# A change to a kernel

A Trainium2 kernel in raw Bass. Each change is traced through the code before it is run; then its result is given, and at the end why.

## The inputs

From the reference program:

~~~python
kernel_name = 'mk_vit_tower_cls_d2_tok_img256_r4_a3536b'
~~~

The reference program's inputs, by name, type and shape:

~~~text
x: float32 [32, 64, 64, 1]
cls_tok: float32 [1, 1, 64]
L0_tok_p_w: float32 [32, 3]
L0_tok_p_b: float32 [32]
L0_tok_fw: float32 [4, 2, 32, 32, 12, 12, 2]
L0_tok_w1_w: float32 [4, 32, 32]
L0_tok_w1_b: float32 [4, 32]
L0_tok_w2_w: float32 [4, 32, 32]
L0_tok_w2_b: float32 [4, 32]
L0_tok_q1_w: float32 [4, 32]
L0_tok_q1_b: float32 [4]
L0_tok_q2_w: float32 [1, 4]
L0_tok_q2_b: float32 [1]
L0_attn_Wq_comp: float32 [64, 64]
L0_attn_Wkv_comp: float32 [64, 64]
L0_attn_Wqc: float32 [64, 48]
L0_attn_Wqr: float32 [64, 16]
L0_attn_Wkc: float32 [64, 48]
L0_attn_Wkr: float32 [64, 16]
L0_attn_Wv: float32 [64, 64]
L0_ffn_attention_mask: float32 [8, 1, 1, 1024]
L0_ffn_wr: float32 [64, 1]
L0_ffn_br: float32 [1]
L0_ffn_w1: float32 [64, 256]
L0_ffn_b1: float32 [256]
L0_ffn_w2: float32 [256, 64]
L0_ffn_b2: float32 [64]
L1_ffn_Wq_pk: float32 [64, 512]
L1_ffn_pk_keys: float32 [2, 64, 8, 32]
L1_ffn_Wq: float32 [64, 512]
L1_ffn_keys_table: float32 [32768, 64]
L1_ffn_values_table: float32 [32768, 64]
L1_ffn_Wo: float32 [512, 64]
~~~

## The kernel

This version passes the check below. Parts that the changes do not touch are left out, as marked.

~~~python
from contextlib import ExitStack
import numpy as np
import concourse.bass as bass
from concourse import mybir
F32 = mybir.dt.float32
U32 = mybir.dt.uint32
BF16 = mybir.dt.bfloat16
ALU = mybir.AluOpType
ACT = mybir.ActivationFunctionType
AX = mybir.AxisListType
B = 32
S = 64
CH = 32
LAYERS = 4
KY = 12
# ... lines 16 to 18 left out
PAIRS = B // 2
CHUNKS = 4
PPC = PAIRS // CHUNKS
BPC = B // CHUNKS
OG = CH // 4
YH = 2
KYP = KY // 2
MODES = KYP * KX
N = BPC * S
CONSTS = {}
def _part(name, array):
    CONSTS[name] = np.asarray(array, np.float64)
def _tables():
    kx = np.array(list(range(KX // 2)) + list(range(S - KX // 2, S)))
    ky = np.arange(KY)
    px = np.arange(S)
    ax = 2 * np.pi * np.outer(kx, px) / S
    ay = 2 * np.pi * np.outer(ky, px) / S
    _part("ident", np.eye(128))
    ixr, ixi = np.zeros((128, 128)), np.zeros((128, 128))
    for b in range(2):
        r, c = slice(24 * b, 24 * b + 24), slice(64 * b, 64 * b + 64)
        ixr[r, c], ixi[r, c] = np.cos(ax), np.sin(ax)
        r = slice(64 + 24 * b, 64 + 24 * b + 24)
        ixr[r, c], ixi[r, c] = -np.sin(ax), np.cos(ax)
    _part("inv_x_re", ixr)
    _part("inv_x_im", ixi)
# ... lines 46 to 55 stand in the diff
        _part(f"fwd_y{h}", fwd)
    _part("fwd_y_in", np.concatenate([np.cos(ay).T, -np.sin(ay).T], 1) / S)
    cos, sin = np.zeros((128, 64)), np.zeros((128, 64))
    for b in range(2):
        cos[64 * b:64 * b + 64, 32 * b:32 * b + 24] = np.cos(ax).T
        sin[64 * b:64 * b + 64, 32 * b:32 * b + 24] = np.sin(ax).T
    _part("fwd_x_cos", cos)
    _part("fwd_x_sin", sin)
    _part("fwd_x_nsin", -sin)
    _part("eye32", np.tile(np.eye(32), (4, 1)))
    grid = np.linspace(0.0, 1.0, S).astype(np.float32)
    for h in range(YH):
        m = np.zeros((67, 32))
        m[32 * h:32 * h + 32] = np.eye(32)
        m[64:66] = 1.0
        m[66] = grid[32 * h:32 * h + 32]
        _part(f"base{h}", m)
    sign = np.ones((128, 1))
    sign[32:64] = sign[96:128] = -1.0
    _part("sign", sign)
    sel = np.zeros((24, KYP, 2, 2))
# ... lines 77 to 83 left out
    fy = np.exp(-1j * ay) / S
# ... lines 85 to 88 left out
    k = np.zeros((2, 2, 3, KYP, KX))
# ... lines 90 to 95 left out
COL = {}
# ... lines 97 to 101 left out
def const_table():
    t = np.zeros((128, CONST_COLS), np.float32)
# ... lines 104 to 110 left out
def wait_for(m, eng, sem, value):
    eng.wait_ge(sem, value)
    if not isinstance(value, int):
        eng.sem_inc(m["waits"], 1)
def spectrum_of_input(nc, io, m):
    with ExitStack() as ctx:
        def sb(name, shape):
            return ctx.enter_context(nc.sbuf_tensor(name, shape, F32))
        def sem(name):
            return ctx.enter_context(nc.semaphore(name))
        cst = m["const"]
        xin = sb("xin", [67, B * S])
        w2raw = sb("w2raw", [CH, LAYERS, CH])
        w2wide = sb("w2wide", [CH, LAYERS, CH, 32])
        q1t = sb("q1t", [CH + 1, NQ])
        lift = sb("lift", [CH + 1, 67])
        b2all = sb("b2all", [CH, LAYERS])
        b2sum = sb("b2sum", [CH, 1])
        head_in = sb("head_in", [67, NQ])
        base = sb("base", [67, YH, NQ, 32])
        lift_x = sb("lift_x", [24, CH])
        lift_c = sb("lift_c", [12, CH])
        pick_x = sb("pick_x", [24, KYP, 4, CH])
        pick_c = sb("pick_c", [12, 4, CH])
        a0 = sb("a0", [24, B * S])
        a0t = sb("a0t", [128, PAIRS, 2, KY])
        x0 = sb("x0", [64, PAIRS, 2, KY])
# ... lines 138 to 143 left out
        taken = sem("prep_bank_taken")
# ... lines 145 to 147 left out
        with nc.Block() as block:
            @block.sync
            def _(sp):
# ... lines 151 to 170 left out
            def _(pool):
                nc.gpsimd.memset(m["mix1"][:, :, :], 0.0)
                nc.gpsimd.memset(m["inv_in"][:, :, :, :], 0.0)
                nc.gpsimd.memset(m["mix2"][:, :, :], 0.0).then_inc(zeroed, 1)
                pool.wait_ge(loads, 16 * SMALL)
                pool.wait_ge(m["weights_in"], 16)
                sign_mixing_weights(pool, m)
            @block.tensor
            def _(pe):
# ... lines 180 to 182 left out
                for l in range(LAYERS):
                    for g in range(OG):
                        c = (l * OG + g) * NQ
                        ins = pe.matmul(bank[HEAD_W % 2][:, c:c + NQ], w2wide[:, l, 4 * g:4 * g + 4].rearrange("p o y -> p (o y)"), q1t[0:CH, :])
                ins.then_inc(filled, 1)
                pe.wait_ge(made, 4)
                for h in range(YH):
                    for n in range(4):
                        step = SHARE + 4 * h + n
                        pe.wait_ge(taken, step - 1)
# ... lines 193 to 195 left out
                for n in range(4):
                    step = FWD_Y + n
                    pe.wait_ge(taken, step - 1)
                    pe.matmul(bank[step % 2][0:24, :], cst[0:64, c:c + w], xin[0:64, 512 * n:512 * n + 512]).then_inc(filled, 1)
                pe.wait_ge(taken, TURN_X)
                for q in range(PAIRS):
                    ins = pe.transpose(bank[TURN_X % 2][:, 24 * q:24 * q + 24], a0[:, 128 * q:128 * q + 128], cst[0:24, 0:24])
                ins.then_inc(filled, 1)
                pe.wait_ge(taken, FWD_X)
                for part, names in enumerate(((("fwd_x_cos", 0), ("fwd_x_sin", 1)), (("fwd_x_cos", 1), ("fwd_x_nsin", 0)))):
                    for i, (name, src) in enumerate(names):
                        k = COL[name][0]
                        ins = pe.matmul(bank[(FWD_X + part) % 2][0:64, 0:PAIRS * KY], cst[:, k:k + 64], a0t[:, :, src, :],
                                        start=(i == 0), stop=(i == 1))
                    ins.then_inc(filled, 1)
                pe.wait_ge(taken, TURN_K)
                for half in range(2):
                    for q in range(8):
                        ins = pe.transpose(bank[(TURN_K + half) % 2][0:24, 64 * q:64 * q + 64],
                                           x0[0:64, 8 * half + q].rearrange("p c k -> p (c k)"), cst[0:64, 0:64])
                    ins.then_inc(filled, 1)
                pe.wait_ge(taken, SPREAD)
                k = COL["coords_hat"][0]
                for y in range(KYP):
                    for half in range(2):
                        step = SPREAD + 2 * y + half
                        pe.wait_ge(taken, step - 1)
                        pe.matmul(bank[step % 2][:, 0:384], pick_x[:, y].rearrange("p a o -> p (a o)"),
                                  x0t[:, 12 * half:12 * half + 12, :].rearrange("p k b -> p (k b)"), start=True, stop=False)
                        kk = k + y * KX + 12 * half
# ... lines 226 to 228 left out
            def _(dve):
# ... lines 230 to 234 left out
                dve.tensor_tensor(lift[0:CH, 65:66], lift[0:CH, 65:66], b2sum[:, :], ALU.add).then_inc(made, 1)
                dve.wait_ge(filled, HEAD_IN + 1)
                dve.tensor_copy(head_in[:, :], bank[HEAD_IN % 2][0:67, 0:NQ]).then_inc(taken, 1)
                dve.wait_ge(taken, 1)
# ... lines 239 to 243 left out
                dve.tensor_tensor(pick_x[:, :, :, :].rearrange("p y a o -> p (y a) o"),
                                  grow(cst[0:24, c:c + 24], 2, CH), grow(lift_x[:, :], 1, 24), ALU.mult)
                c = COL["pick_part"][0]
                dve.tensor_tensor(pick_c[:, :, :], grow(cst[0:12, c:c + 4], 2, CH), grow(lift_c[:, :], 1, 4), ALU.mult).then_inc(made, 1)
                dve.wait_ge(filled, HEAD_W + 1)
                dve.tensor_copy(m["head_w"][:, :, :], bank[HEAD_W % 2][:, 0:128].rearrange("p (l c) -> p l c", l=LAYERS)).then_inc(taken, 1)
                for h in range(YH):
                    for n in range(4):
                        step = SHARE + 4 * h + n
                        dve.wait_ge(filled, step + 1)
                        dve.tensor_copy(m["qacc"][:, h, 512 * n:512 * n + 512], bank[step % 2][:, :]).then_inc(taken, 1)
                for n in range(4):
                    step = FWD_Y + n
                    dve.wait_ge(filled, step + 1)
                    dve.tensor_copy(a0[:, 512 * n:512 * n + 512], bank[step % 2][0:24, :]).then_inc(taken, 1)
                dve.wait_ge(filled, TURN_X + 1)
                dve.tensor_copy(a0t[:, :, :, :].rearrange("p q c k -> p (q c k)"), bank[TURN_X % 2][:, 0:384]).then_inc(taken, 1)
                for part in range(2):
                    dve.wait_ge(filled, FWD_X + part + 1)
                    dve.tensor_copy(x0[:, :, part, :], bank[(FWD_X + part) % 2][0:64, 0:PAIRS * KY].rearrange("p (q k) -> p q k", k=KY))\
                       .then_inc(taken, 1)
                for half in range(2):
                    dve.wait_ge(filled, TURN_K + half + 1)
                    dve.tensor_copy(x0t[:, :, 16 * half:16 * half + 16],
                                    bank[(TURN_K + half) % 2][0:24, :].rearrange("p (b k) -> p k b", k=32)[:, 0:KX]).then_inc(taken, 1)
                for y in range(KYP):
                    for half in range(2):
                        step = SPREAD + 2 * y + half
                        dve.wait_ge(filled, step + 1)
                        dve.tensor_copy(m["spec"][:, y, 12 * half:12 * half + 12, :].rearrange("p k b -> p (k b)"), bank[step % 2][:, 0:384])\
                           .then_inc(taken, 1)
BLOCKS = 12
BM = MODES // BLOCKS
# ... lines 277 to 283 stand in the diff
DVE_ITEMS = ITEMS - ACT_ITEMS
def by_act(j):
    return j // 2 + 1
def by_dve(j):
    return (j + 1) // 2
def load_mixing_weights(sp, io, m, l):
    src = io["mixw"][bass.ds(l, 1)].rearrange("l p m -> p (l m)")
    sp.dma_start(m["mixw"][:, :, :, :].rearrange("p m c o -> p (m c o)"), src).then_inc(m["weights_in"], 16)
def sign_mixing_weights(pool, m):
    c = COL["sign"][0]
    real = m["mixw"][:, :, 0, :]
    pool.tensor_scalar(real, real, m["const"][:, c:c + 1], None, ALU.mult).then_inc(m["signed"], 1)
def fourier_layers(nc, io, m):
    with ExitStack() as ctx:
        def sb(name, shape):
            return ctx.enter_context(nc.sbuf_tensor(name, shape, F32))
        def sem(name):
            return ctx.enter_context(nc.semaphore(name))
        cst, spec, inv_in, qacc = m["const"], m["spec"], m["inv_in"], m["qacc"]
# ... lines 303 to 310 stand in the diff
        w1 = sb("w1_now", [128, 128])
        w2 = sb("w2_now", [128, 128])
        hw = sb("head_now", [128, OG * NQ, 32])
        dc = sb("dc_now", [CH, 2])
# ... lines 315 to 320 stand in the diff
        td = sem("ring_taken_by_dve")
        dc_in = sem("dc_bias_added")
        y_full = sem("fwd_y_filled")
        ya = sem("fwd_y_taken_by_act")
        yd = sem("fwd_y_taken_by_dve")
        q_full = sem("head_filled")
        q_in = sem("head_added")
        gv = g2[:, :].rearrange("p (k b x) -> p k b x", k=KYP, b=B)
        ft = g[:, :].rearrange("p (k x b) -> p k x b", k=KYP, b=B)
        specf = spec[:, :, :, :].rearrange("p k x b -> p (k x b)")
        mixf = mixw[:, :, :, :].rearrange("p m c o -> p m (c o)")
        def C(name, rows=128):
            c, _, w = COL[name]
            return cst[0:rows, c:c + w]
        def bases(l):
            return l * ITEMS, l * ACT_ITEMS + 1, l * DVE_ITEMS + 1
        def chunk_bases(l, ch, size):
            f, a, d = bases(l)
            return f + HEADPART + ch * size, a + by_act(HEADPART - 1) + ch * (size // 2), d + by_dve(HEADPART - 1) + ch * (size // 2)
        def pe_layer(pe, l, last):
            f, a, d = bases(l)
            def taken(j, a=a, d=d):
                wait_for(m, pe, ta, a + by_act(j))
                if j > 0:
                    wait_for(m, pe, td, d + by_dve(j))
            def slot(j, a=a, d=d):
                if j < 4:
                    if j == 0:
                        wait_for(m, pe, ta, a)
                        wait_for(m, pe, td, d)
                elif j % 2 == 0:
                    wait_for(m, pe, ta, a + by_act(j - 4))
                else:
                    wait_for(m, pe, td, d + by_dve(j - 4))
# ... lines 355 to 357 left out
            for blk in range(BLOCKS):
                for mem in range(2):
                    slot(j)
# ... lines 361 to 364 left out
                    ins.then_inc(full, 1)
                    j += 1
            ins = None
            for blk in range(BLOCKS):
                slot(j)
                taken(2 * blk + 1)
                ins = pe.matmul(ring[j % 4][:, 0:BN], w1[:, :], g[:, BN * blk:BN * blk + BN])
                ins.then_inc(full, 1)
                j += 1
            taken(j - 1)
            wait_for(m, pe, dc_in, 2 * l + 2)
            for p in range(PAIRS):
                for half in range(2):
                    slot(j)
                    for i in range(3):
                        ins = pe.transpose(ring[j % 4][0:48, 128 * i:128 * i + 128],
                                           gv[:, 3 * half + i, 2 * p:2 * p + 2, :].rearrange("p b x -> p (b x)"), C("ident"))
                    ins.then_inc(full, 1)
                    j += 1
            assert j == HEADPART
            size = SHORT if last else FULL
            with pe.Fori(0, CHUNKS) as ch:
                pe_chunk(pe, l, ch, last, size)
            if last:
                return
            fc, ac, dcount = chunk_bases(l, CHUNKS, size)
            wait_for(m, pe, ta, ac)
            wait_for(m, pe, td, dcount)
            for blk in range(TAIL):
                if blk >= 4:
                    wait_for(m, pe, td, dcount + blk - 3)
                pe.matmul(ring[blk % 4][:, 0:BN], w2[:, :], g[:, BN * blk:BN * blk + BN]).then_inc(full, 1)
        def pe_chunk(pe, l, ch, last, size):
            f, a, d = chunk_bases(l, ch, size)
            n = l * CHUNKS + ch
            def taken(j):
                wait_for(m, pe, ta, a + by_act(j))
                if j > 0:
                    wait_for(m, pe, td, d + by_dve(j))
            def slot(j):
                if j == 0:
                    wait_for(m, pe, ta, a)
                    wait_for(m, pe, td, d)
                elif j >= 4 and j % 2 == 0:
                    wait_for(m, pe, ta, a + by_act(j - 4))
                elif j >= 4:
                    wait_for(m, pe, td, d + by_dve(j - 4))
# ... lines 412 to 437 stand in the diff
            for k in range(2 * OG):
                if k + 2 < 2 * OG:
                    inv_y(k + 2)
                og, h = k // 2, k % 2
                taken(first + k)
                ins = pe.matmul(qb[h][:, :], hw[:, NQ * og:NQ * og + NQ].rearrange("p q y -> p (q y)"), r[:, k % 4],
                                start=(og == 0), stop=(og == OG - 1))
                if og == OG - 1:
                    ins.then_inc(q_full, 1)
                if not last:
                    if h == 0 and og >= 2:
                        wait_for(m, pe, ya if og % 2 == 0 else yd, (l * CHUNKS + ch) * 4 + og // 2)
                    for p in range(PPC):
                        ins = pe.matmul(yb[og % 2][:, 96 * p:96 * p + 96], r[:, k % 4, 128 * p:128 * p + 128], C(f"fwd_y{h}"),
                                        start=(h == 0 and p == 0), stop=(h == 1 and p == PPC - 1))
                    if h == 1:
                        ins.then_inc(y_full, 1)
            j = first + 2 * OG
            if last:
                return
            wait_for(m, pe, ya, n * 4 + 4)
            wait_for(m, pe, yd, n * 4 + 4)
            for pp in range(2):
                for c in range(2):
                    slot(j)
                    names = ("fwd_x_cos", "fwd_x_sin") if c == 0 else ("fwd_x_nsin", "fwd_x_cos")
                    for mem in range(2):
                        for src in range(2):
                            ins = pe.matmul(b(j)[64 * mem:64 * mem + 64, 0:384], C(names[src]),
                                            at[:, 2 * pp + mem, :, src, :], start=(src == 0), stop=(src == 1))
# ... lines 468 to 474 stand in the diff
                        k = 2 * (3 * half + i)
                        ins = pe.transpose(b(j)[:, 128 * i:128 * i + 128],
                                           fx[:, pp, k:k + 2].rearrange("p k c o -> p (k c o)"), C("ident"))
                    ins.then_inc(full, 1)
                    j += 1
            assert j == FULL
        def take_layer(e, copy, relu, me, l, last):
            done = (ta, td)[me]
            f, a, d = bases(l)
            def item(j, steps, f=f):
                if j % 2 != me:
                    return
                e.wait_ge(full, f + j + 1)
                for s in steps[:-1]:
                    s()
                steps[-1]().then_inc(done, 1)
            j = 0
            for blk in range(BLOCKS):
                for mem in range(2):
                    rows = slice(64 * mem, 64 * mem + 64)
                    item(j, [lambda j=j, rows=rows, blk=blk: copy(g[rows, BN * blk:BN * blk + BN], ring[j % 4][rows, 0:BN])])
                    j += 1
            for blk in range(BLOCKS):
                item(j, [lambda j=j, blk=blk: copy(
                    gv[:, blk // 2, :, BM * (blk % 2):BM * (blk % 2) + BM].rearrange("p b x -> p x b"),
                    ring[j % 4][:, 0:BN].rearrange("p (x b) -> p x b", b=B))])
                if blk == 0 and me == 1:
                    e.wait_ge(ta, a + by_act(j))
                    e.wait_ge(ready, l + 1)
                    e.tensor_scalar(gv[0:CH, 0, :, 0], gv[0:CH, 0, :, 0], dc[:, 0:1], None, ALU.add).then_inc(dc_in, 1)
                j += 1
            for p in range(PAIRS):
                for half in range(2):
# ... lines 508 to 514 stand in the diff
            size = SHORT if last else FULL
            with e.Fori(0, CHUNKS) as ch:
                take_chunk(e, copy, relu, me, l, ch, last, size)
            if last or me == 0:
                return
            fc, ac, dcount = chunk_bases(l, CHUNKS, size)
            for blk in range(TAIL):
                e.wait_ge(full, fc + blk + 1)
                e.tensor_tensor(specf[:, BN * blk:BN * blk + BN], ring[blk % 4][:, 0:BN],
                                specf[:, BN * blk:BN * blk + BN], ALU.add).then_inc(td, 1)
            e.wait_ge(td, dcount + 1)
            e.tensor_scalar(specf[0:CH, 0:B], specf[0:CH, 0:B], dc[:, 1:2], None, ALU.add).then_inc(dc_in, 1)
        def take_chunk(e, copy, relu, me, l, ch, last, size):
            f, a, d = chunk_bases(l, ch, size)
            done = (ta, td)[me]
            n = l * CHUNKS + ch
            def b(j):
                return ring[j % 4]
            def item(j, step):
                if j % 2 != me:
                    return
# ... lines 536 to 548 stand in the diff
                    return
                e.wait_ge(y_full, n * OG + og + 1)
                copy(at[:, :, 4 * og:4 * og + 4].rearrange("p q o c k -> p q (o c k)"),
                     yb[og % 2][:, 0:384].rearrange("p (q n) -> p q n", q=PPC)).then_inc((ya, yd)[me], 1)
            for k in range(2 * OG):
                item(j, lambda: relu(r[:, k % 4], b(j)[:, :]))
                j += 1
                if k % 2 == 1 and k >= 3:
                    take_y(k // 2 - 1)
            take_y(OG - 1)
            if me == 1:
                for h in range(2):
                    e.wait_ge(q_full, 2 * n + h + 1)
                    e.tensor_tensor(qacc[:, h, bass.ds(ch * N, N)], qb[h][:, :], qacc[:, h, bass.ds(ch * N, N)],
                                    ALU.add).then_inc(q_in, 1)
            if last:
                return
            for pp in range(2):
                for c in range(2):
                    item(j, lambda: copy(fx[:, pp, :, c, :].rearrange("p k o -> p o k"),
                                         b(j)[:, 0:384].rearrange("p (o k) -> p o k", k=KY)))
                    j += 1
            for pp in range(2):
                for half in range(2):
                    item(j, lambda: copy(
                        ft[:, 3 * half:3 * half + 3, :, bass.ds(ch * BPC + 4 * pp, 4)].rearrange("p k x b -> p k b x"),
                        b(j)[:, 0:384].rearrange("p (k b x) -> p k b x", k=3, b=4)[:, :, :, 0:KX]))
                    j += 1
        with nc.Block() as block:
            @block.sync
            def _(sp):
                with sp.Fori(1, LAYERS) as l:
                    sp.wait_ge(full, (l - 1) * ITEMS + PLAN_MIX)
# ... lines 582 to 590 stand in the diff
                    pe_layer(pe, l, False)
                pe_layer(pe, LAYERS - 1, True)
            @block.scalar
            def _(act):
                def copy(o, i):
# ... lines 596 to 601 stand in the diff
                take_layer(act, copy, relu, 0, LAYERS - 1, True)
            @block.vector
            def _(dve):
                def relu(o, i):
                    return dve.tensor_scalar(o, i, 0.0, None, ALU.max)
                def small_weights(l):
                    at_l = bass.ds(l, 1)
                    dve.wait_ge(dc_in, 2 * l + 1)
                    dve.tensor_copy(w1[:, :], m["mix1"][:, at_l, :].rearrange("p l o -> p (l o)"))
                    dve.tensor_copy(w2[:, :], m["mix2"][:, at_l, :].rearrange("p l o -> p (l o)"))
                    dve.tensor_scalar(dc[:, 0:1], m["dc1"][:, at_l], float(S), None, ALU.mult)
# ... lines 613 to 618 stand in the diff
                    small_weights(l)
                    take_layer(dve, dve.tensor_copy, relu, 1, l, False)
                small_weights(LAYERS - 1)
                take_layer(dve, dve.tensor_copy, relu, 1, LAYERS - 1, True)
def tower_head(nc, io, m):
    with ExitStack() as ctx:
        h, qacc = m["h"], m["qacc"]
        wq = ctx.enter_context(nc.sbuf_tensor("head_out_w", [128, 32], F32))
        q2b = ctx.enter_context(nc.sbuf_tensor("q2b", [S, 1], F32))
        bank = [ctx.enter_context(nc.psum_tensor(f"tok{i}", [128, 512], F32)) for i in range(4)]
        loads = ctx.enter_context(nc.semaphore("head_loads"))
        wready = ctx.enter_context(nc.semaphore("head_w_ready"))
        relued = ctx.enter_context(nc.semaphore("head_relued"))
        full = ctx.enter_context(nc.semaphore("tok_filled"))
        taken = ctx.enter_context(nc.semaphore("tok_taken"))
        with nc.Block() as block:
            @block.sync
            def _(sp):
                sp.dma_start(q2b[:, :], io["q2b"].partition_broadcast(S).rearrange("p a b -> p (a b)")).then_inc(loads, 16)
# ... lines 638 to 640 left out
            def _(dve):
# ... lines 642 to 647 left out
                for i in range(4):
                    dve.wait_ge(full, i + 1)
                    dve.tensor_scalar(h[0:S, 8 * i:8 * i + 8, :].rearrange("p b y -> p (b y)"), bank[i][0:S, :], q2b[:, 0:1], None,
                                      ALU.add).then_inc(taken, 1)
            @block.tensor
            def _(pe):
                pe.wait_ge(wready, 1)
                for i in range(4):
# ... lines 656 to 660 left out
                    ins.then_inc(full, 1)
# ... lines 662 to 672 left out
def _token_tables():
    pos = np.concatenate([np.arange(1, T), [0]])
    TOKC["ident"] = np.eye(128)
    TOKC["causal"] = np.where(pos[None, :] <= pos[:, None], 0.0, NEG)
    TOKC["before"] = (pos[None, :] < pos[:, None]) * 1.0
    half = 8
    theta = (1.0 / 10000.0 ** (np.arange(half, dtype=np.float32) / half)).astype(np.float32)
    ang = np.outer(theta, pos.astype(np.float32)).astype(np.float32).astype(np.float64)
    cos, sin = np.ones((64, T)), np.zeros((64, T))
    cos[48:] = np.repeat(np.cos(ang), 2, 0)
    sin[48:] = np.repeat(np.sin(ang), 2, 0) * np.tile([[-1.0], [1.0]], (half, 1))
    TOKC["rope_cos"] = np.tile(cos, (2, 1))
    TOKC["rope_sin"] = np.tile(sin, (2, 1))
# ... lines 686 to 692 left out
def token_table():
    t = np.zeros((128, TOKC_COLS), np.float32)
# ... lines 695 to 701 left out
class Chain:
    def __init__(self, eng, sem, base=0, m=None):
        self.eng, self.sem, self.base, self.n, self.m = eng, sem, base, 0, m
    def __call__(self, ins):
# ... lines 706 to 708 left out
        if self.m:
            self.eng.sem_inc(self.m["waits"], 1)
def norm_sems(ctx, nc, name):
    return {k: ctx.enter_context(nc.semaphore(f"{name}_{k}")) for k in ("input", "squared", "spread", "rooted", "done", "chain")}
def norm_vector(dve, n, k, link, x, y, sq, s, centre=True):
# ... lines 714 to 730 left out
    dve.tensor_tensor(y, y if centre else x, grow(rec, 2, S), ALU.mult).then_inc(n["done"], 1)
    dve.wait_ge(n["done"], k)
# ... lines 733 to 737 left out
def turn_tokens(pe, ident, x, bank, full, n=0):
    for g, (b0, nb) in enumerate(GROUPS):
        for i in range(nb):
            ins = pe.transpose(bank[g][0:S, T * i:T * i + T], x[:, b0 + i, :], ident[0:T, 0:T])
        ins.then_inc(full, 1)
def take_turned(act, xt, bank, full, taken):
    for g, (b0, nb) in enumerate(GROUPS):
        act.wait_ge(full, g + 1)
        act.activation(xt[:, T * b0:T * (b0 + nb)], bank[g][0:S, 0:T * nb], ACT.Copy).then_inc(taken, 1)
def attend_sems(ctx, nc, name):
    names = ("scores_full", "scores_taken", "maxed", "shifted", "exped", "summed", "inverted", "probs",
             "turned_full", "turned_taken", "out_full", "out_taken")
    return {k: ctx.enter_context(nc.semaphore(f"{name}_{k}")) for k in names}
def attend_tensor(pe, a, k, ident, qt, kt, v, probs, probs_t, bank):
# ... lines 752 to 757 left out
    for g, (b0, nb) in enumerate(GROUPS):
        for i in range(nb):
            ins = pe.transpose(bank[g][0:T, T * i:T * i + T], probs[:, b0 + i, :], ident[0:T, 0:T])
# ... lines 761 to 796 left out
def latent_attention(nc, io, m):
    with ExitStack() as ctx:
        def sb(name, shape):
            return ctx.enter_context(nc.sbuf_tensor("la_" + name, shape, F32))
        def sem(name):
            return ctx.enter_context(nc.semaphore("la_" + name))
# ... lines 803 to 814 left out
        ident = tc(m, "ident")
        with nc.Block() as block:
            @block.sync
            def _(sp):
# ... lines 819 to 823 left out
            def _(pe):
# ... lines 825 to 827 left out
                pe.wait_ge(n["done"], 1)
                turn_tokens(pe, ident, xn, bank, tfull)
# ... lines 830 to 849 left out
                attend_tensor(pe, a, 0, ident, lambda b: qt[:, T * b:T * b + T], lambda b: kt[:, T * b:T * b + T],
                              lambda b: v[:, b, :], probs, probs_t, bank)
            @block.vector
            def _(dve):
# ... lines 854 to 873 left out
            def _(act):
# ... lines 875 to 885 left out
def routed_feed_forward(nc, io, m):
    with ExitStack() as ctx:
        def sb(name, shape):
            return ctx.enter_context(nc.sbuf_tensor("ff_" + name, shape, F32))
        def sem(name):
            return ctx.enter_context(nc.semaphore("ff_" + name))
# ... lines 892 to 902 left out
        ident = tc(m, "ident")
        with nc.Block() as block:
            @block.sync
            def _(sp):
# ... lines 907 to 914 left out
            def _(pe):
                pe.wait_ge(loads, 96)
                pe.wait_ge(wide, 1)
                pe.wait_ge(n["done"], 1)
                turn_tokens(pe, ident, xn, bank, tfull)
# ... lines 920 to 936 left out
                for g in range(B // VB):
# ... lines 938 to 940 left out
                    for i in range(VB):
                        b = VB * g + i
                        ins = pe.transpose(bank[(5, 6, 7, 0)[g]][0:T, S * i:S * i + S], yt[:, T * b:T * b + T], ident[0:S, 0:S])
                    ins.then_inc(ofull, 1)
            @block.scalar
            def _(act):
# ... lines 947 to 960 left out
            def _(dve):
# ... lines 962 to 971 left out
                link(dve.tensor_tensor(ties[:, :, :], probs[:, :, :], grow(tc(m, "ident")[0:T, 0:T], 1, B), ALU.mult))
                link(dve.tensor_reduce(own, ties[:, :, :], AX.X, ALU.add))
                link(dve.tensor_tensor(ties[:, :, :], probs[:, :, :], grow(own, 2, T), ALU.is_equal))
                link(dve.tensor_tensor(ties[:, :, :], ties[:, :, :], grow(tc(m, "before"), 1, B), ALU.mult))
# ... lines 976 to 989 left out
def similarity_attention(nc, io, m):
    with ExitStack() as ctx:
        def sb(name, shape):
            return ctx.enter_context(nc.sbuf_tensor("sa_" + name, shape, F32))
        def sem(name):
            return ctx.enter_context(nc.semaphore("sa_" + name))
# ... lines 996 to 1006 left out
        ident = tc(m, "ident")
        REST = TOK - 128 * (KT - 1)
        with nc.Block() as block:
            @block.gpsimd
            def _(pool):
# ... lines 1012 to 1017 left out
            def _(pe):
                pe.wait_ge(n["done"], 2)
                turn_tokens(pe, ident, xn, bank, tfull)
                pe.wait_ge(ttaken, NG)
                for t in range(KT):
                    r = REST if t == KT - 1 else 128
                    ins = pe.transpose(bank[t // 8][0:r, S * (t % 8):S * (t % 8) + S], ft[:, 128 * t:128 * t + r], ident[0:S, 0:S])
# ... lines 1025 to 1028 left out
                with pe.Fori(0, 5) as c:
                    q = ft[:, bass.ds(c * CHN, CHN)]
# ... lines 1031 to 1046 left out
                for g, (b0, nb) in enumerate(GROUPS):
                    if g == 1:
                        pe.wait_ge(exped, 5 * KT + 1)
                    for i in range(nb):
                        b = b0 + i
                        ins = pe.transpose(bank[g][0:T, T * i:T * i + T], att_t[:, T * b:T * b + T], ident[0:T, 0:T])
                    ins.then_inc(ofull, 1)
            @block.scalar
            def _(act):
# ... lines 1056 to 1058 left out
                act.sem_inc(exped, 1)
                with act.Fori(0, 5) as c:
# ... lines 1061 to 1065 left out
            def _(dve):
# ... lines 1067 to 1077 left out
                dve.sem_inc(ataken, 1)
                with dve.Fori(0, 5) as c:
                    dve.wait_ge(afull, c + 1)
                    dve.tensor_copy(att_t[:, bass.ds(c * CHN, CHN)], bank[4][0:T, 0:CHN]).then_inc(ataken, 1)
# ... lines 1082 to 1091 left out
HEADS = 8
KEYS = 64
TOP = 16
GROUPS_K = 2 * HEADS
TILES = B // 2
DENSE = 3
# ... lines 1098 to 1100 left out
BATCHES = CHUNKS_K // 4
# ... lines 1102 to 1105 left out
def memory_attention(nc, io, m):
    with ExitStack() as ctx:
        def sb(name, shape, dt=F32):
            return ctx.enter_context(nc.sbuf_tensor("me_" + name, shape, dt))
        def sem(name):
            return ctx.enter_context(nc.semaphore("me_" + name))
        h, xn, sq, s, xt = (m[k] for k in ("h", "xn", "sq", "stats", "xt"))
        ident = tc(m, "ident")
# ... lines 1114 to 1129 left out
        half = sb("half", [128, 2, HEADS * TOP], U32)
# ... lines 1131 to 1182 left out
        inv_ready = sem("inv_z_ready")
# ... lines 1184 to 1195 left out
        def choose(dve, u, R, part):
# ... lines 1197 to 1243 left out
            dve.tensor_scalar(half[0:R, 0, :], c, 4, None, ALU.logical_shift_right)
            dve.tensor_scalar(half[0:R, 1, :], c, TOP - 1, None, ALU.bitwise_and)
            link(dve.tensor_copy(posb[0:R], pos[0:R]))
            link(dve.tensor_copy(halff[0:R], half[0:R]))
# ... lines 1248 to 1289 left out
        def dense_turn(pe, t):
            wait_for(m, pe, dense_ready, DENSE * t + DENSE)
            for d in range(DENSE):
                o = slice(128 * d, 128 * d + 128)
                pe.transpose(bank[DS[0]][:, o], below[:, d].rearrange("p i k -> p (i k)"), ident[:, :])
# ... lines 1295 to 1308 left out
        def split_vector_low(dve, t):
# ... lines 1310 to 1313 left out
            dve.tensor_copy(inv_z[:, :], total[:, GH:]).then_inc(inv_ready, 1)
            dve.wait_ge(inv_ready, t + 1)
        def dense_tensor(pe, t, d):
            first = (DENSE * t + d) * BATCHES
            tokens = slice(128 * d, 128 * d + 128)
            def marks(b):
                if b >= 2:
                    wait_for(m, pe, penalty_made, first + b - 1)
# ... lines 1322 to 1324 left out
            def scores(b):
                if b >= 2:
                    wait_for(m, pe, wt_made, first + b - 1)
# ... lines 1328 to 1336 left out
            for b in range(BATCHES):
                wait_for(m, pe, penalty_made, first + b + 1)
# ... lines 1339 to 1343 left out
                wait_for(m, pe, wt_made, first + b + 1)
# ... lines 1345 to 1351 left out
        def dense_scalar(act, t, d, choice=None):
            first = (DENSE * t + d) * BATCHES
            def penal(b):
                act.wait_ge(marks_full, first + b + 1)
# ... lines 1356 to 1358 left out
            for b in range(BATCHES):
                if b == BATCHES // 2 and choice is not None:
                    exp_weights(act, choice, 128)
                act.wait_ge(ds_full, first + b + 1)
                if b >= 2:
                    act.wait_ge(dense_summed, first + b - 1)
# ... lines 1365 to 1367 left out
            act.wait_ge(dense_summed, first + BATCHES)
            act.wait_ge(inv_ready, t + 1)
# ... lines 1370 to 1387 left out
        def attend_c(dve, t):
            dve.wait_ge(out_full, t + 1)
            hb = h[:, bass.ds(2 * t, 2), :]
# ... lines 1391 to 1425 left out
        def tensor_out(pe, t, taken_before):
            wait_for(m, pe, p_ready, t + 1)
            for g, (u0, nu) in enumerate(UNIT_BANKS):
                for i in range(nu):
                    ins = pe.transpose(unit(g, u0, i)[0], probs[:, u0 + i, :], ident[0:T, 0:T])
# ... lines 1431 to 1446 left out
        def turn_kv(pe, t):
            for f in range(2):
# ... lines 1449 to 1451 left out
                for i in range(4):
                    ins = pe.transpose(bank[KVB[f]][:, 128 * i:128 * i + 128], kv[:, 4 * f + i, :], ident[:, :])
# ... lines 1454 to 1470 left out
        def copy_x(act, t):
            act.wait_ge(sim_full, t + 1)
            act.activation(xtile[:, :].rearrange("p (b t) -> p b t", b=2),
                           xt[:, bass.ds(2 * T * t, 2 * T)].rearrange("p (b t) -> p b t", b=2)[:, :, 0:S], ACT.Copy)\
               .then_inc(x_ready, 1)
        def copy_xq(act, t):
            act.wait_ge(q_full, 3 * t)
            act.activation(xq[:, :], xt[:, bass.ds(2 * T * t, 2 * T)], ACT.Copy).then_inc(xq_ready, 1)
# ... lines 1479 to 1487 left out
        def scalar_tile(act, t, ahead=True, choose_next=True, attend=True):
# ... lines 1489 to 1515 left out
            for f in range(2):
# ... lines 1517 to 1519 left out
                act.activation(kvt[:, hs, :, S], kvt_cls[:, hs, bass.ds(2 * t, 2)], ACT.Copy).then_inc(kvt_ready, 1)
        def gather(pool, t):
            for hd in range(GH):
# ... lines 1523 to 1525 left out
                for j in range(TOP):
                    pool.indirect_dma_start(got[:, hd, j, :], None, io["table"],
                                            bass.IndirectOffsetOnAxis(rows[:, hd, j:j + 1], 0)).then_inc(gathered[hd], 16)
        with nc.Block() as block:
            @block.sync
            def _(sp):
# ... lines 1532 to 1547 left out
            def _(pool):
                pool.memset(threshold[:, :], BIG * (TOP + 0.5)).then_inc(spread_made, 1)
                wait_for(m, pool, cls_posted, 1)
                for hd in range(HEADS):
                    for j in range(TOP // 4):
                        k = TOP // 4 * hd + j
                        pool.indirect_dma_start(got[:, 3 + k // TOP, k % TOP, :], None, io["table"],
                                                bass.IndirectOffsetOnAxis(rows_cls[:, hd, j:j + 1], 0)).then_inc(cls_gathered, 16)
                pool.wait_ge(folded, GROUPS_K)
                pool.wait_ge(spread_made, 2)
                with pool.Fori(0, TILES) as t:
                    gather(pool, t)
            @block.tensor
            def _(pe):
                pe.sem_inc(dense_turned, 1)
# ... lines 1563 to 1565 left out
                wait_for(m, pe, n["done"], 1)
                turn_tokens(pe, ident, xn, bank, tfull)
# ... lines 1568 to 1581 left out
                with pe.Fori(1, TILES - 2) as t:
# ... lines 1583 to 1588 left out
            def _(act):
# ... lines 1590 to 1599 left out
                act.activation(minus[:, :], ident[:, :], ACT.Copy, scale=-1.0)
                act.activation(one[:, :], ident[:, :], ACT.Copy)
# ... lines 1602 to 1612 left out
                with act.Fori(1, TILES - 2) as t:
# ... lines 1614 to 1627 left out
            def _(dve):
# ... lines 1629 to 1631 left out
                dve.sem_inc(out_added, 1)
# ... lines 1633 to 1659 left out
                with dve.Fori(1, TILES - 2) as t:
# ... lines 1661 to 1665 left out
                attend_c(dve, TILES - 1)
def program(nc, io, out):
    with ExitStack() as ctx:
        def sb(name, shape):
            return ctx.enter_context(nc.sbuf_tensor(name, shape, F32))
        m = {"h": sb("h", [T, B, S]), "waits": ctx.enter_context(nc.semaphore("waits"))}
        with ExitStack() as tower:
            def tsb(name, shape):
                return tower.enter_context(nc.sbuf_tensor(name, shape, F32))
            m["const"] = tsb("const", [128, CONST_COLS])
            m["mix1"] = tsb("mix1", [128, LAYERS, 128])
            m["mix2"] = tsb("mix2", [128, LAYERS, 128])
            m["dc1"] = tsb("dc1", [CH, LAYERS])
            m["dc2"] = tsb("dc2", [CH, LAYERS])
            m["q2col"] = tsb("q2col", [128, 1])
            m["head_w"] = tsb("head_w", [128, LAYERS, OG * NQ])
            m["qacc"] = tsb("qacc", [128, YH, B * S])
            m["spec"] = tsb("spec", [128, KYP, KX, B])
# ... lines 1684 to 1690 stand in the diff
        m["tok_const"] = sb("tok_const", [128, TOKC_COLS])
        m["xn"] = sb("xn", [T, B, S])
        m["sq"] = sb("sq", [T, B, S])
        m["stats"] = sb("stats", [T, 5 * B])
        m["xt"] = sb("xt", [S, KT * 128])
        release = ctx.enter_context(ExitStack())
        for name in ("probs", "probs_t"):
            m[name] = release.enter_context(nc.sbuf_tensor(name, [T, B, T], F32))
        latent_attention(nc, io, m)
        routed_feed_forward(nc, io, m)
        similarity_attention(nc, io, m)
        release.close()
        memory_attention(nc, io, m)
        store(nc, m, out)
def store(nc, m, out):
    with nc.semaphore("stored") as stored, nc.Block() as block:
        @block.sync
        def _(sp):
# ... lines 1709 to 1712 left out
def laid_out(i):
# ... lines 1714 to 1733 left out
    w = w.reshape(LAYERS, 2, KYP, 2, CH, KX, CH)
    w = w.transpose(0, 3, 1, 4, 2, 5, 6)
    w = np.stack([w, w[:, :, ::-1]], 6)
    a["mixw"] = w.reshape(LAYERS, 128, -1)
# ... lines 1738 to 1772 left out
~~~

## The check

Each version is built for the chip and then run in the instruction-level simulator with its race detector on. The run must end, and the outputs must be finite and agree with the reference within bounds. A version can fail by a data race, a semaphore race, a deadlock, NaN or inf, wrong values, a read of memory that it has not written, or a refusal by the build. The simulator fills memory that was never written with NaN and refuses most reads of bytes that still belong to an earlier tile.

## Change 1, to the kernel above

~~~diff
--- before.py
+++ after.py
@@ -46,10 +46,10 @@
     w = np.where(ky == 0, 1.0, 2.0)[:, None] / S
     for h in range(YH):
         ys = slice(32 * h, 32 * h + 32)
-        inv, fwd = np.zeros((96, 128)), np.zeros((128, 96))
+        inv, fwd = np.zeros((112, 128)), np.zeros((128, 96))
         for o in range(4):
-            inv[24 * o:24 * o + 12, 32 * o:32 * o + 32] = (w * np.cos(ay))[:, ys]
-            inv[24 * o + 12:24 * o + 24, 32 * o:32 * o + 32] = (-w * np.sin(ay))[:, ys]
+            inv[12 * o:12 * o + 12, 32 * o:32 * o + 32] = (w * np.cos(ay))[:, ys]
+            inv[64 + 12 * o:64 + 12 * o + 12, 32 * o:32 * o + 32] = (-w * np.sin(ay))[:, ys]
             fwd[32 * o:32 * o + 32, 24 * o:24 * o + 12] = np.cos(ay)[:, ys].T / S
             fwd[32 * o:32 * o + 32, 24 * o + 12:24 * o + 24] = -np.sin(ay)[:, ys].T / S
         _part(f"inv_y{h}", inv)
@@ -277,7 +277,7 @@
 BN = BM * B
 PLAN_MIX, PLAN_TURN = 2 * BLOCKS, 2 * PAIRS
 HEADPART = PLAN_MIX + BLOCKS + PLAN_TURN
-FULL, SHORT = 40, 32
+FULL, SHORT = 32, 24
 TAIL = BLOCKS
 ITEMS = HEADPART + CHUNKS * FULL + TAIL
 ACT_ITEMS = (HEADPART + 1) // 2 + CHUNKS * FULL // 2
@@ -303,8 +303,8 @@
         mixw = m["mixw"]
         g = sb("mixed", [128, MODES * B])
         g2 = sb("mixed_w1", [128, MODES * B])
-        z = sb("z", [128, PPC, CH, 2, KY])
-        zt = sb("zt", [96, OG, N])
+        inv_now = sb("inv_now", [128, PPC, CH * KY])
+        zt = sb("zt", [112, OG, N])
         r = sb("relu", [128, 4, N])
         at = sb("act_t", [128, PPC, OG * 4, 2, KY])
         fx = sb("act_x", [128, 2, KY, 2, CH])
@@ -315,6 +315,7 @@
         bank = [ctx.enter_context(nc.psum_tensor(f"bank{i}", [128, 512], F32)) for i in range(8)]
         qb, yb, ring = bank[0:2], bank[2:4], bank[4:8]
         weights_in, signed = m["weights_in"], m["signed"]
+        inv_ready, gap_zero = sem("inv_now_ready"), sem("gap_zeroed")
         ready = sem("layer_weights_ready")
         full = sem("ring_filled")
         ta = sem("ring_taken_by_act")
@@ -412,26 +413,21 @@
             def b(j):
                 return ring[j % 4]
             j = 0
-            for p in range(PPC):
-                rhs = inv_in[0:112, bass.ds(ch * PPC + p, 1)].rearrange("p a k o -> p (a k o)")
-                for c in range(2):
-                    slot(j)
-                    pe.matmul(b(j)[:, 0:384], C("inv_x_im" if c else "inv_x_re", 112), rhs).then_inc(full, 1)
-                    j += 1
-            taken(j - 1)
+            wait_for(m, pe, inv_ready, n + 1)
             for og in range(OG):
                 slot(j)
                 for p in range(PPC):
-                    ins = pe.transpose(b(j)[0:96, 128 * p:128 * p + 128],
-                                       z[:, p, 4 * og:4 * og + 4].rearrange("p o c k -> p (o c k)"), C("ident"))
+                    for c in range(2):
+                        ins = pe.matmul(b(j)[64 * c:64 * c + 48, 128 * p:128 * p + 128], inv_now[0:112, p, 48 * og:48 * og + 48],
+                                        C("inv_x_im" if c else "inv_x_re", 112))
                 ins.then_inc(full, 1)
                 j += 1
             first = j
             def inv_y(k):
                 slot(first + k)
                 if k % 2 == 0:
-                    taken(8 + k // 2)
-                pe.matmul(b(first + k)[:, :], C(f"inv_y{k % 2}", 96), zt[:, k // 2]).then_inc(full, 1)
+                    taken(k // 2)
+                pe.matmul(b(first + k)[:, :], C(f"inv_y{k % 2}", 112), zt[:, k // 2]).then_inc(full, 1)
             wait_for(m, pe, q_in, 2 * n + 1)
             inv_y(0)
             inv_y(1)
@@ -468,7 +464,7 @@
                     ins.then_inc(full, 1)
                     j += 1
             for pp in range(2):
-                taken(32 + 2 * pp + 1)
+                taken(24 + 2 * pp + 1)
                 for half in range(2):
                     slot(j)
                     for i in range(3):
@@ -508,7 +504,7 @@
                     steps = []
                     for c in range(2):
                         steps.append(lambda j=j, c=c, p=p, half=half: copy(
-                            inv_in[64 * c:64 * c + 48, p, 6 * half:6 * half + 6, :],
+                            inv_in[64 * c:64 * c + 48, p, :, 6 * half:6 * half + 6].rearrange("p o k -> p k o"),
                             ring[j % 4][0:48, 0:384].rearrange("p (k c o) -> p k c o", c=2, o=CH)[:, :, c, :]))
                     item(j, steps)
                     j += 1
@@ -536,13 +532,11 @@
                 e.wait_ge(full, f + j + 1)
                 step().then_inc(done, 1)
             j = 0
-            for p in range(PPC):
-                for c in range(2):
-                    item(j, lambda: copy(z[:, p, :, c, :].rearrange("p o k -> p k o"),
-                                         b(j)[:, 0:384].rearrange("p (k o) -> p k o", o=CH)))
-                    j += 1
             for og in range(OG):
-                item(j, lambda: copy(zt[:, og], b(j)[0:96, :]))
+                if j % 2 == me:
+                    e.wait_ge(full, f + j + 1)
+                    copy(zt[0:48, og], b(j)[0:48, :])
+                    copy(zt[64:112, og], b(j)[64:112, :]).then_inc(done, 1)
                 j += 1
             def take_y(og):
                 if last or og % 2 != me:
@@ -582,9 +576,26 @@
                     load_mixing_weights(sp, io, m, l)
             @block.gpsimd
             def _(pool):
-                with pool.Fori(1, LAYERS) as l:
+                pool.memset(zt[:, :, :], 0.0).then_inc(gap_zero, 1)
+                def copy_chunk(ch):
+                    pool.tensor_copy(inv_now[:, :, :], inv_in[:, bass.ds(ch * PPC, PPC)].rearrange("p q o k -> p q (o k)"))\
+                        .then_inc(inv_ready, 1)
+                def chunks(l, size):
+                    f, a, d = bases(l)
+                    wait_for(m, pool, ta, a + by_act(HEADPART - 1))
+                    wait_for(m, pool, td, d + by_dve(HEADPART - 1))
+                    copy_chunk(0)
+                    with pool.Fori(1, CHUNKS) as ch:
+                        wait_for(m, pool, full, f + HEADPART + (ch - 1) * size + OG)
+                        copy_chunk(ch)
+                chunks(0, FULL)
+                with pool.Fori(1, LAYERS - 1) as l:
                     wait_for(m, pool, weights_in, 16 * l + 16)
                     sign_mixing_weights(pool, m)
+                    chunks(l, FULL)
+                wait_for(m, pool, weights_in, 16 * LAYERS)
+                sign_mixing_weights(pool, m)
+                chunks(LAYERS - 1, SHORT)
             @block.tensor
             def _(pe):
                 with pe.Fori(0, LAYERS - 1) as l:
@@ -596,6 +607,7 @@
                     return act.activation(o, i, ACT.Copy)
                 def relu(o, i):
                     return act.activation(o, i, ACT.Relu)
+                act.wait_ge(gap_zero, 1)
                 act.sem_inc(ta, 1)
                 with act.Fori(0, LAYERS - 1) as l:
                     take_layer(act, copy, relu, 0, l, False)
@@ -613,6 +625,7 @@
                     dve.tensor_scalar(dc[:, 1:2], m["dc2"][:, at_l], float(S), None, ALU.mult)
                     dve.tensor_tensor(hw[:, :, :], grow(C("eye32"), 1, OG * NQ),
                                       grow(m["head_w"][:, at_l, :].rearrange("p l c -> p (l c)"), 2, 32), ALU.mult).then_inc(ready, 1)
+                dve.wait_ge(gap_zero, 1)
                 for start_at_one in (td, dc_in, q_in):
                     dve.sem_inc(start_at_one, 1)
                 with dve.Fori(0, LAYERS - 1) as l:
@@ -1684,7 +1697,7 @@
             m["mixw"] = tsb("mixw", [128, MODES, 2, CH])
             m["weights_in"] = tower.enter_context(nc.semaphore("mix_weights_loaded"))
             m["signed"] = tower.enter_context(nc.semaphore("mix_weights_signed"))
-            m["inv_in"] = tsb("inv_in", [128, PAIRS, KY, CH])
+            m["inv_in"] = tsb("inv_in", [128, PAIRS, CH, KY])
             spectrum_of_input(nc, io, m)
             fourier_layers(nc, io, m)
             tower_head(nc, io, m)
~~~

### Trace

1. Hunks in order.
 - Tables: `inv_y{h}` becomes 112 rows, with cosine rows at 12o and sine rows at 64+12o.
 - Constants: `FULL, SHORT` go to 32, 24.
 - Buffers: `z` is removed, `inv_now` [128, 4, 384] is added, and `zt` gets 112 partitions.
 - Semaphores: `inv_ready` and `gap_zero` are added.
 - `pe_chunk`: the x stage and the transposes merge into matmuls with stationary `inv_now`. `taken(8 + k // 2)` becomes `taken(k // 2)`, and 32 becomes 24 in the fx wait.
 - `take_layer`: `inv_in` is written in (o, k) order.
 - `take_chunk`: the `z` copies go, and `zt` is taken in two pieces.
 - GpSimd: it zeroes `zt`, copies each chunk into `inv_now`, and signs weights between layers.
 - ScalarE and VectorE wait for `gap_zero`. `inv_in` is reshaped to [128, PAIRS, CH, KY].

2. Counts. HEADPART = 24 + 12 + 32 = 68. A full chunk has 8 (zt) + 16 (relu) + 4 (fx) + 4 (ft) = 32 items, and a short one 8 + 16 = 24. ITEMS = 68 + 128 + 12 = 208. ACT_ITEMS = 34 + 64 = 98, so DVE_ITEMS = 110 = 34 + 64 + 12. Chunk starts 68, 100, 132 and 164 are all multiples of 4, so `ring[j % 4]` local to a chunk agrees with the tail's `ring[blk % 4]`. The counts agree.

3. Is the merged matmul the same arithmetic? Before, `z` was Cx.T @ inv_in, and a transpose followed. Now lhsT = `inv_now[0:112, p, 48*og:48*og+48]` (K=112, M=48) and rhs = Cx [112, 128], giving [48, 128] with row 12o+k and column (b, x). For og=1 the slice 48:96 is channels 4..7 times 12 modes. The table rows `12 * o` and `64 + 12 * o` name the same places for c=0 and c=1. The pairing `inv_x_im if c else inv_x_re` is unchanged. Values match.

4. Is that matmul legal? Output is at partitions 0..47 or 64..111, so the column tile starts are 0 and 64. Columns 128p..128p+127 for p=0..3 fill one 2 KiB bank. Operands are in SBUF, output in PSUM. Each is a single complete group in its own columns. The Trainium skill on PSUM says a first matmul clears bits and not data over bank × quadrants, so p=1 leaves p=0's numbers intact, and c=1 touches quadrants 2 and 3 only. Nothing accumulates here.

5. Who writes each byte read? PSUM partitions 48..63 are not read: the copies take `b(j)[0:48, :]` and `b(j)[64:112, :]`. `zt[48:64]` is read by `inv_y`, where the table is zero, but the read still takes those bytes, so they must have been written. `pool.memset(zt[:, :, :], 0.0)` covers all 112 partitions and 8 groups, and later copies never touch 48..63. Both copying engines wait `gap_zero` before their first item, and PE waits on their counts. For `inv_in`, rows 48..63 and 112..127 come from the earlier block's memset, made on the whole tensor. `inv_now` reads are covered in full by the 128-partition copy.

6. Layout of `inv_in`. The destination `[.., p, :, 6h:6h+6]` rearranged to p k o receives source p k o from `(k c o)`; half 1 fills k=6..11. The copy flattens (o k) to 384 elements. The shapes agree.

7. Does GpSimd copy chunk 0 after all head items? For layer 0 it waits ta ≥ 1 + by_act(67) = 35 and td ≥ 1 + by_dve(67) = 35; ScalarE adds 1 + 34, VectorE 1 + 34. For layer 1 it is 98+35 and 110+35, with previous totals 99 and 111. Each wait is reached exactly after the last `inv_in` write.

8. Can `inv_now` be overwritten while PE reads it? Copy 1 waits full ≥ f + 68 + 0·32 + 8, which is the eighth matmul group of chunk 0, the last reader. Copy 3 waits f + 68 + 64 + 8. In the last layer size is 24, so copy 3 waits f + 68 + 48 + 8, right again. MATMULs complete in program order per the skill's TensorE page, so the eighth increment covers all eight groups. At a layer change, the ta/td wait follows head items that come after PE's chunk 3.
 PE waits `inv_ready` ≥ n+1; GpSimd makes one increment per chunk, 16 in total: n=0 needs 1, n=7 needs 8, n=15 needs 16. The removed loop's `taken(j - 1)` protected `z`; this wait takes its role.

9. Could the next head overwrite `inv_in` while chunk 3 is being copied? PE passes chunk 3 only after that copy's `inv_ready`, and new head items follow PE's later `full`. Ordered.

10. `zt` and its waits. `taken(0)` asks ta a+1, which is item 0 by ScalarE. `taken(1)` asks a+1 and d+1. `taken(7)` asks a+4 and d+4, the last item. The uncounted first copy precedes the counted one on the same engine; the skill calls ScalarE and VectorE queues strict FIFO, but issue order alone is not completion. Is the first one landed? `take_layer` in the printed code relies on the same two-step form (`steps[:-1]` then an increment), and VectorE's next operation does not start until the pipe has emptied, by the skill's DRAIN section. For ScalarE the skill describes back-to-back ACTIVATEs overlapping by about 93 ns, yet each piece streams 512 elements (about 427 ns), so the first ends well before the second completes. The consumer is PE, after the later increment.
 Overwrite of `zt` in the next chunk: its copies wait for `full` raised by PE after all sixteen `inv_y` reads.

11. Ring slots. Item 0 waits for everything before it, so banks 4..7 are free for items 0..3. Item 4 waits ta a+1, item 5 waits td d+1. The first relu items 8 and 9 wait by_act(4)=3 and by_dve(5)=3. No bank has two users.

12. fx and ft. fx items are 24..27. `taken(25)` needs ta +13 and td +13, covering items 0..25; pp=1 uses `taken(27)`. Correct. `r[:, k % 4]` reuse is as before: `inv_y(k)` issues after the q and y matmuls of k-3.

13. Does GpSimd block the weights? Layer 1's DMA brings `weights_in` to 32, matched by 16·1+16; l=2 needs 48 and the tail needs 64. PE needs the sign for layer l+1 only after layer l's tail, while GpSimd's last wait in layer l is met in chunk 2. The DMA for l waits only for layer l-1's mixing. No cycle. ta, td, full and `inv_ready` each have one incrementing engine.

14. Space and engine rules. `inv_now` is 6144 bytes per partition against `z`'s 12288, so SBUF use shrinks. GpSimd touches only SBUF. The table packing in `const_table` is left out; the printed `C(name, rows)` takes 112 rows of the 128-row table, and the column width stays 128.

15. Weighing. No step leaves a fault. The riskiest new access is GpSimd's overwrite of `inv_now` while PE may still use it, closed within a layer by `wait_for(m, pool, full, f + HEADPART + (ch - 1) * size + OG)` and at a layer change by the ta/td wait. The next is the gap `zt[48:64]`, closed by the memset and two `gap_zero` waits. The forecast is a pass, with residual doubt about a 48-column output at partition 64 and unseen lines.

Verdict before the run: it passes the check (chance of passing: 86 in 100).

### Result

The version passed the check.

## Why change 1 passed

A near version failed with a data race:

~~~text
RaceCondition: Single-core race (core 0)
WRITE(inv_now) without proper synchronization with prior op READ(inv_now) which is PE instruction #535, but this WRITE is only synchronized with PE instructions through #533.
Prior Instruction I-1207 :  PE Matmult out=[dt.float32@bank4_set+32768:[[512, 48], [1, 128]]] in=[dt.float32@const_set+256:[[1317, 112], [1, 128]], dt.float32@inv_now_set+192:[[1536, 112], [1, 48]]] start_tensor_calc=True stop_tensor_calc=True tile_size=(128, 64) tile_position=(0, 64) 
Current Instruction I-347 :  PL TensorCopy out=[dt.float32@inv_now_set:[[1536, 128], [1, 1536]]] in=[dt.float32@inv_in_set:R[Pool_tmp_354][[6144, 128], [1, 1536]]]  update:S[inv_now_ready]++1
~~~

From that version to this one:

~~~diff
--- before.py
+++ after.py
@@ -316,5 +316,5 @@
         qb, yb, ring = bank[0:2], bank[2:4], bank[4:8]
         weights_in, signed = m["weights_in"], m["signed"]
-        inv_ready, inv_used, gap_zero = sem("inv_now_ready"), sem("inv_now_used"), sem("gap_zeroed")
+        inv_ready, gap_zero = sem("inv_now_ready"), sem("gap_zeroed")
         ready = sem("layer_weights_ready")
         full = sem("ring_filled")
@@ -423,5 +423,4 @@
                 ins.then_inc(full, 1)
                 j += 1
-            pe.sem_inc(inv_used, 1)
             first = j
             def inv_y(k):
@@ -579,18 +578,23 @@
             def _(pool):
                 pool.memset(zt[:, :, :], 0.0).then_inc(gap_zero, 1)
-                pool.sem_inc(inv_used, 1)
-                def chunks(l):
-                    _, a, d = bases(l)
+                def copy_chunk(ch):
+                    pool.tensor_copy(inv_now[:, :, :], inv_in[:, bass.ds(ch * PPC, PPC)].rearrange("p q o k -> p q (o k)"))\
+                        .then_inc(inv_ready, 1)
+                def chunks(l, size):
+                    f, a, d = bases(l)
                     wait_for(m, pool, ta, a + by_act(HEADPART - 1))
                     wait_for(m, pool, td, d + by_dve(HEADPART - 1))
-                    with pool.Fori(0, CHUNKS) as ch:
-                        wait_for(m, pool, inv_used, l * CHUNKS + ch + 1)
-                        pool.tensor_copy(inv_now[:, :, :], inv_in[:, bass.ds(ch * PPC, PPC)].rearrange("p q o k -> p q (o k)"))\
-                            .then_inc(inv_ready, 1)
-                chunks(0)
-                with pool.Fori(1, LAYERS) as l:
+                    copy_chunk(0)
+                    with pool.Fori(1, CHUNKS) as ch:
+                        wait_for(m, pool, full, f + HEADPART + (ch - 1) * size + OG)
+                        copy_chunk(ch)
+                chunks(0, FULL)
+                with pool.Fori(1, LAYERS - 1) as l:
                     wait_for(m, pool, weights_in, 16 * l + 16)
                     sign_mixing_weights(pool, m)
-                    chunks(l)
+                    chunks(l, FULL)
+                wait_for(m, pool, weights_in, 16 * LAYERS)
+                sign_mixing_weights(pool, m)
+                chunks(LAYERS - 1, SHORT)
             @block.tensor
             def _(pe):
~~~

`inv_now` is one buffer refilled four times per layer, so the weak point is GpSimd's overwrite while TensorE still reads the previous chunk. Within a layer, what holds it is `wait_for(m, pool, full, f + HEADPART + (ch - 1) * size + OG)`. `full` is raised by `ins.then_inc(full, 1)` on a matmul, so its eighth count in the chunk means that the last matmul reading `inv_now` has completed. With `size` 32 the wait before copy 1 is f + 76 and before copy 3 f + 140. In the last layer, with 24, copy 3 waits for f + 124. That is why `size` is passed and the last layer split off: each wait then names the last reader's own count.

The near version waited instead on `inv_used`, raised by a bare `pe.sem_inc(inv_used, 1)` after the loop. The message names that pair: the `TensorCopy` into `inv_now` against `Matmult` I-1207, PE instruction #535, with synchronization only through #533. The operand offset 192 (4 × 48 elements), the output in `bank4`, which is `ring[0]`, and its start at partition 64 (32768 / 512) match `og` 4, `p` 0, `c` 1. The deciding rule comes from a skill page, PSUM, and the message agrees: a sequencer instruction waits only for dispatch of earlier work, while an increment attached to the engine instruction fires at its completion. On a chip the near version could overwrite weights still being read; not run.

The trace in hindsight. The forecast was right. Step 8 decided it: the eighth `full` increment of the chunk is carried by the last matmul that reads `inv_now`; its thresholds recount to f + 76, f + 140 and, for the short layer, f + 124. Step 10 is false in "VectorE's next operation does not start until the pipe has emptied": the skill's Vector page says a next operation that is not held starts earlier, and that DRAIN is no visibility fence. Here the second `zt` copy is held, because its output and input start in quadrant 2 after quadrant 0. Its ScalarE half is a timing inference. Step 14 leaned on the left-out `const_table`. The run settles step 15's doubt about a 48-column output at partition 64 for build and simulator only.

To carry over. When a single buffer read by TensorE is refilled by another engine, check that the count the writer waits on is attached to the last reading matmul or a later one, or raised by an engine that has waited for such a count, and not to a bare `sem_inc` after it with no wait or drain in between, and recompute that count for every chunk size.
